# A change to a kernel

A Trainium2 kernel in raw Bass. Each change is traced through the code before it is run; then its result is given, and at the end why.

## The inputs

The reference program's inputs, by name, type and shape:

~~~text
L0_attn_a_x: float32 [8, 512, 128]
L0_attn_a_W_K: float32 [16, 64, 128]
L0_attn_a_W_Q: float32 [16, 64, 128]
L0_attn_a_W_V: float32 [16, 64, 128]
L0_attn_a_W_O: float32 [128, 1024]
L0_attn_b_attn_norm_w: float32 [128]
L0_attn_b_Wq: float32 [128, 1024]
L0_attn_b_Wk: float32 [128, 1024]
L0_attn_b_Wv: float32 [128, 1024]
L0_attn_b_Wo: float32 [1024, 128]
L0_attn_b_attn_out_norm_w: float32 [128]
L0_attn_b_mlp_norm_w: float32 [128]
L0_attn_b_Wgate: float32 [128, 512]
L0_attn_b_Wup: float32 [128, 512]
L0_attn_b_Wdown: float32 [512, 128]
L0_ffn_gamma: float32 [128]
L0_ffn_beta: float32 [128]
L0_ffn_Wr: float32 [128, 8]
L0_ffn_br: float32 [8]
L0_ffn_W1: float32 [8, 128, 512]
L0_ffn_b1: float32 [8, 512]
L0_ffn_W2: float32 [8, 512, 128]
L0_ffn_b2: float32 [8, 128]
~~~

## The kernel

This version passes the check below. Parts that the changes do not touch are left out, as marked.

~~~python
import concourse.bass as bass
from concourse import mybir
# ... lines 3 to 8 stand in the diff
ACT = mybir.ActivationFunctionType
AX = mybir.AxisListType
P = 128
B, T, D = 8, 512, 128
NT = T // P
EPS = 1e-5
START = 8
MASKED = -1e10
HA, DHA = 16, 64
ND = HA * NT
HB, DB = 8, 128
INTER = 512
E, F = 8, 512
FC = F // P
# ... lines 23 to 27 left out
REGION = B * T + BLK
def build_hybrid(nc, x, W_K, W_Q, W_V, W_O, attn_norm_w, Wq, Wk, Wv, Wo, out_norm_w, mlp_norm_w,
                 Wgate, Wup, Wdown, gamma, beta, Wr, br, W1, b1, W2, b2, out):
    root = ExitStack()
    with root:
        def sb(name, shape, dt=f32, at=root):
            return at.enter_context(nc.sbuf_tensor(name, shape, dt))
        def sem(name, at=root):
            if at is root:
                return at.enter_context(nc.semaphore(name))
            handle = nc.alloc_semaphore(name=name)
            at.semaphores.append(handle)
            return handle
        @contextmanager
        def stage():
            with ExitStack() as st:
# ... lines 44 to 46 left out
                nc.all_engine_barrier()
# ... lines 48 to 57 stand in the diff
        Wdown_sb = sb("Wdown_sb", [P, INTER // P, D])
# ... lines 59 to 65 left out
        gamma_col, beta_col, attn_norm_col, out_norm_col, mlp_norm_col = (
# ... lines 67 to 89 left out
        xg = nc.dram_tensor("expert_in", (E * REGION, W), f32, kind="Internal").ap()
# ... lines 91 to 100 stand in the diff
            WV_sb = sb("WV_sb", [P, HA // 2, D], at=st)
            WO_sb = sb("WO_sb", [P, HA * DHA], at=st)
            WOT_sb = sb("WOT_sb", [P, HA // 2, D], at=st)
# ... lines 104 to 108 left out
            s_fill = sem("s_fill")
# ... lines 110 to 115 stand in the diff
            with nc.Block() as block:
                @block.sync
                def _(sp):
# ... lines 119 to 121 left out
                    for b in range(B):
                        sp.dma_start(x_sb[:, b * NT:(b + 1) * NT, :],
# ... lines 124 to 130 stand in the diff
                    sp.dma_start(Wq_sb, Wq.rearrange("d (h k) -> d h k", k=DB)).then_inc(s_lin, 16)
                    sp.dma_start(Wk_sb, Wk.rearrange("d (h k) -> d h k", k=DB)).then_inc(s_lin, 16)
                    sp.dma_start(Wo_sb[:, :, :], Wo.rearrange("(h v) d -> v h d", v=DB)).then_inc(s_lin, 16)
# ... lines 134 to 170 left out
                def _(act):
# ... lines 172 to 177 left out
                    act.dma_start(br_sb[:, :], br.partition_broadcast(P)).then_inc(s_small, 16)
# ... lines 179 to 185 stand in the diff
                            nc.scalar.activation(dst[:, first:first + 3 * step + 1:step, :],
                                                 bank[job % 7][:, :].rearrange("p (h e) -> p h e", e=D),
                                                 ACT.Copy, scale=scale).then_inc(s_evac, 1)
                            job += 1
                @block.tensor
                def _(pe):
                    job = 0
# ... lines 193 to 198 stand in the diff
                        ps = next_bank()
                        for m in range(4):
                            h = k // 2 + 2 * (4 * (k % 2) + m)
                            r = slice(DHA * (h % 2), DHA * (h % 2) + DHA)
                            mm = nc.tensor.matmul(ps[:, m * D:(m + 1) * D], WK_sb[r, h // 2, :], WQ_sb[r, h // 2, :],
                                                  start=True, stop=True)
                        mm.then_inc(s_prod, 1)
                        job += 1
                    pe.wait_ge(s_const, CONSTS)
                    for k in range(2):
                        ps = next_bank()
# ... lines 210 to 215 left out
                    for k in range(4):
                        ps = next_bank()
                        if k == 0:
                            pe.wait_ge(s_evac, 6)
                        for m in range(4):
                            h = k // 2 + 2 * (4 * (k % 2) + m)
                            r = slice(DHA * (h % 2), DHA * (h % 2) + DHA)
                            mm = nc.tensor.matmul(ps[:, m * D:(m + 1) * D], WV_sb[r, h // 2, :], WOT_sb[r, h // 2, :],
                                                  start=True, stop=True)
                        mm.then_inc(s_prod, 1)
                        job += 1
                    pe.wait_ge(s_small, 160)
                    n = E * FC + 5
# ... lines 229 to 234 stand in the diff
            if n >= ring:
                return ring
            return min(ring, per_row + n - max(m for m in range(per_row) if m % ring == n))
# ... lines 238 to 245 stand in the diff
                self.bn = sb(name + "_bn", [P, 2, NT, 6], at=at)
                self.mv = sb(name + "_mv", [P, 2, NT, 2], at=at)
# ... lines 248 to 253 stand in the diff
                    self.sum_sb = sb(name + "_xz", [P, 2, NT, D], at=at)
                if want_htok:
                    self.htok_sb = sb(name + "_htok", [P, 2, NT, D], at=at)
                self.stats = sem(name + "_stats_ready", at)
                self.counted = sem(name + "_stats_counted", at)
                self.moments = sem(name + "_moments_ready", at)
                self.pool_step = sem(name + "_pool_step", at)
                self.rstd = sem(name + "_rstd_ready", at)
                self.xn = sem(name + "_xn_ready", at)
                self.y = sem(name + "_y_ready", at)
# ... lines 264 to 270 stand in the diff
            def dve_stats(self, dve, b, u):
                for t in range(NT):
                    nc.vector.bn_stats(self.bn[:, u, t, :],
                                       self.src[:, bass.ds(b * NT + t, 1), :]).then_inc(self.stats, 1)
                dve.wait_ge(self.stats, START + b * NT + NT)
                dve.sem_inc(self.counted, 1)
                for t in range(NT):
                    nc.vector.bn_aggr(self.mv[:, u, t, :], self.bn[:, u, t, :]).then_inc(self.moments, 1)
# ... lines 279 to 329 left out
            def pool_finish(self, pool, b, u):
# ... lines 331 to 334 left out
                if self.want_htok:
                    nc.gpsimd.tensor_tensor(self.htok_sb[:, u, :, :], self.xn_sb[:, u, :, :],
                                            wn_sb[:, :].unsqueeze(1).to_broadcast([P, NT, D]),
                                            ALU.mult).then_inc(self.htok, 1)
            def pe_transpose(self, pe, b, u):
                pe.wait_ge(self.xn, START + b * NT + NT)
                for t in range(NT):
                    mm = nc.tensor.transpose(self.bankT[:, t * P:(t + 1) * P], self.xn_sb[:, u, t, 0:D], ident[:, :])
# ... lines 343 to 353 stand in the diff
        def each_row(eng, row):
# ... lines 355 to 359 left out
        def is_row(b, which):
            return isinstance(b, int) and b == which
# ... lines 362 to 370 left out
        class Route:
# ... lines 372 to 377 left out
            def __init__(self, name, at, bankR):
                self.bankR = bankR
                self.norm = Ahead(name, at, LN_LN, x_sb, gamma_col, beta_col, in_place=True, bankT=bankR)
                self.logit = sb(name + "_logit", [P, NT, E], f32, at=at)
                self.shifted = sb(name + "_shifted", [P, NT, E], f32, at=at)
                self.ex = sb(name + "_ex", [P, NT, E], f32, at=at)
                self.top = sb(name + "_top", [P, NT, E], f32, at=at)
                self.topid = sb(name + "_topid", [P, NT, E], u32, at=at)
                self.topidf = sb(name + "_topidf", [P, NT, E], f32, at=at)
                self.rmax = sb(name + "_rmax", [P, NT, 1], f32, at=at)
                self.rsum = sb(name + "_rsum", [P, NT, 1], f32, at=at)
                self.rrec = sb(name + "_rrec", [P, NT, 1], f32, at=at)
                self.is_k = sb(name + "_is_k", [P, TOP, NT, E], at=at)
                self.picked = sb(name + "_picked", [P, TOP, NT, E], at=at)
                self.sel = sb(name + "_sel", [P, NT, E], bf16, at=at)
                self.row_sel = sb(name + "_row_sel", [P, E], at=at)
                self.run = sb(name + "_run", [P, E], at=at)
                self.place = sb(name + "_place", [P, NT, E], at=at)
                self.slotf = sb(name + "_slotf", [P, TOP, NT], at=at)
                self.slot = sb(name + "_slot", [P, 2, NT, TOP], i32, at=at)
                self.logits_ready = sem(name + "_logits_ready", at)
                self.shifted_ready = sem(name + "_shifted_ready", at)
                self.ex_ready = sem(name + "_ex_ready", at)
                self.step = sem(name + "_route_step", at)
                self.sel_ready = sem(name + "_sel_ready", at)
                self.run_ready = sem(name + "_run_ready", at)
                self.rank_ready = sem(name + "_rank_ready", at)
                self.slot_ready = sem(name + "_slot_ready", at)
                self.tagged = sem(name + "_tagged", at)
                self.xnT_ready = sem(name + "_xnT_ready", at)
                self.may_scatter = sem(name + "_may_scatter", at)
                self.scattered = [sem(f"{name}_scattered{u}", at) for u in range(2)]
                self.of_dve = (self.shifted_ready, self.step, self.sel_ready, self.run_ready, self.slot_ready,
                               self.tagged, *self.norm.of_dve)
                self.of_pe = (self.logits_ready, self.rank_ready, self.norm.tr)
                self.of_act = (self.ex_ready, self.xnT_ready)
                self.of_pool = self.norm.of_pool
# ... lines 415 to 514 left out
            def pool_scatter(self, pool, b, u, tiles=range(NT)):
                pool.wait_ge(self.slot_ready, START + b + 1)
                pool.wait_ge(self.norm.xn, START + b * NT + NT)
                pool.wait_ge(self.tagged, START + 2 * b + 2)
                pool.sem_inc(self.may_scatter, 1)
                for t in tiles:
                    for k in range(TOP):
                        pool.indirect_dma_start(
# ... lines 523 to 536 stand in the diff
                self.b2_c_ready, self.const_ready = sem("b2_c_ready", at), sem("const_ready", at)
# ... lines 538 to 543 stand in the diff
                for src in (Wq_sb, Wk_sb):
                    for k in range(2):
                        for m in range(4):
                            mm = nc.tensor.transpose(bank[job][:, m * P:(m + 1) * P], src[:, 4 * k + m, :], ident[:, :])
                        mm.then_inc(self.product, 1)
                        job += 1
                pe.wait_ge(self.rb1_ready, E)
                pe.wait_ge(s_big, 96)
                pe.wait_ge(experts.plan_step, 1)
                for e in range(E):
                    for c in range(FC):
                        mm = nc.tensor.matmul(bank[7][0:E, 0:D], self.rb1[:, e, c, :], W2_sb[:, e, c, :],
# ... lines 556 to 558 left out
                for k in range(2):
                    for m in range(4):
                        h = 4 * k + m
                        mm = nc.tensor.matmul(bank[job][:, m * D:(m + 1) * D], self.WqT[:, h, :], self.WkT[:, h, :],
                                              start=True, stop=True)
                    mm.then_inc(self.product, 1)
                    job += 1
                pe.wait_ge(self.c_ready, 1)
                pe.wait_ge(self.b2_c_ready, 1)
                nc.tensor.matmul(bank[7][0:E, 0:D], ones[:, 0:E], self.c[:, :], start=True,
# ... lines 569 to 587 stand in the diff
                for e in range(E):
                    nc.vector.tensor_scalar(self.rb1[:, e, :, e], b1_col[:, e * FC:(e + 1) * FC], 0.0, None,
                                            ALU.max).then_inc(self.rb1_ready, 1)
            def dve(self, dve):
                dve.wait_ge(self.c_done, 1)
                nc.vector.tensor_tensor(self.c[:, :], bank[7][0:E, 0:D], b2_sb[:, :],
                                        ALU.add).then_inc(self.c_ready, 1)
                dve.wait_ge(self.c_ready, 1)
                nc.vector.tensor_tensor(self.b2_c[:, :], b2_sb[:, :], self.c[:, :],
                                        ALU.subtract).then_inc(self.b2_c_ready, 1)
# ... lines 598 to 603 stand in the diff
                                        ALU.add).then_inc(self.const_ready, 1)
                dve.wait_ge(self.const_ready, 1)
# ... lines 606 to 611 stand in the diff
                                          bank[5 + g][:, :].rearrange("p (e d) -> p e d", d=D)
                                          ).then_inc(self.moe_copied, 1)
        class Experts:
            def __init__(self, name, at):
                self.counts = sb(name + "_x_counts", [P, E], at=at)
                self.over = sb(name + "_x_over", [P, E, MAX_BLOCKS], at=at)
                self.nblocks = sb(name + "_x_nblocks", [P, E], at=at)
                self.fillf = sb(name + "_x_fillf", [P, E], at=at)
                self.counted, self.plan_step = sem(name + "_x_counted", at), sem(name + "_x_plan_step", at)
                self.plan_ready = sem(name + "_x_plan_ready", at)
                self.filled = sem(name + "_x_filled", at)
                self.xb = sb(name + "_x_xb", [P, BT, W], at=at)
                self.second = sb(name + "_x_second", [P, BT], at=at)
                self.first = sb(name + "_x_first", [P, BT], at=at)
                self.next_token = sb(name + "_x_next_token", [P, BT], at=at)
                self.this_to = sb(name + "_x_this_to", [P, BT], at=at)
                self.to = sb(name + "_x_to", [P, BT], i32, at=at)
                self.xbT = sb(name + "_x_xbT", [P, BLK], at=at)
                self.hid = sb(name + "_x_hid", [P, FC, BLK], at=at)
                self.yb = sb(name + "_x_yb", [P, BT, D], at=at)
                self.bankX, self.bankH, self.bankY = bank[0], bank[1:1 + FC], bank[1 + FC]
                self.loaded = sem(name + "_x_block_loaded", at)
                self.transposed = sem(name + "_x_block_transposed", at)
                self.xbT_ready = sem(name + "_x_xbT_ready", at)
                self.up_done = [sem(f"{name}_x_up_done{c}", at) for c in range(FC)]
                self.hid_ready = [sem(f"{name}_x_hid_ready{c}", at) for c in range(FC)]
                self.down_done = sem(name + "_x_down_done", at)
                self.y_ready = [sem(f"{name}_x_y_ready{t}", at) for t in range(BT)]
                self.first_ready = sem(name + "_x_first_ready", at)
                self.next_token_ready, self.this_to_ready = sem(name + "_x_next_token_ready", at), sem(name + "_x_this_to_ready", at)
                self.second_known = sem(name + "_x_second_known", at)
                self.to_ready = [sem(f"{name}_x_to_ready{t}", at) for t in range(BT)]
                self.stored = [sem(f"{name}_x_tile_stored{t}", at) for t in range(BT)]
                self.may_store = sem(name + "_x_may_store", at)
                self.name = name
# ... lines 647 to 768 left out
            def pool_work(self, pool):
# ... lines 770 to 779 left out
                for t in range(BT):
# ... lines 781 to 791 stand in the diff
            rowsum = sb("rowsum", [P, 8], at=st)
            rinv = sb("rinv", [P, 8], at=st)
# ... lines 794 to 803 stand in the diff
            prob_ready = sem("a_prob_ready", st)
            rinv_ready = sem("a_rinv_ready", st)
            Vs_ready = sem("a_Vs_ready", st)
            row_done = sem("a_row_done", st)
            x_done = sem("a_x_done", st)
            x_complete = sem("a_x_complete", st)
            ROUTE_STATS, ROUTE_NORM, ROUTE_TR, ROUTE_LOGITS, ROUTE_EXP, ROUTE_RANK = 1, 5, 11, 14, 20, 31
            ROUTE_DVE = {17: route.dve_logit, 18: route.dve_rmax, 19: route.dve_shift, 22: route.dve_top,
# ... lines 812 to 818 stand in the diff
                @block.tensor
                def _(pe):
                    begin(pe, G_done, V_done, scores_ready, row_done, ahead.tr, *route.of_pe)
# ... lines 822 to 841 stand in the diff
                        h, i = step(n)
                        if n == 0:
                            pe.wait_ge(x_done, START + b)
                        pe.wait_ge(prob_ready, START + b * ND + n + 1)
                        pe.wait_ge(Vs_ready, START + b * ND + n + 1)
                        for j in range(i + 1):
                            mm = nc.tensor.matmul(bankO[:, j * D:(j + 1) * D],
                                                  prob[:, h % 2, start[i] + j * P:start[i] + (j + 1) * P],
                                                  Vs[:, n % 8, :], start=(n == 0 and j == 0),
                                                  stop=(h == HA - 1), skip_group_check=True)
                        if n == ND - 1:
# ... lines 853 to 858 stand in the diff
                                for i in range(NT):
                                    V(b, u, 0, i)
                                G(b, u, 1)
                            elif n < ND and n % NT == 0 and n // NT + 1 < HA:
# ... lines 863 to 885 left out
                    pe.wait_ge(G_ready, START + B * HA)
                    pe.wait_ge(V_ready, START + B * NT * 4)
                    folding.pe(pe, experts)
# ... lines 889 to 901 stand in the diff
                        act.wait_ge(Vs_ready, START + b * ND + 4 * NT * max(g - 1, 0))
                        nc.scalar.activation(Vraw[:, g % 2, i, :, :],
                                             bankV[n % 2][:, :].rearrange("p (h e) -> p h e", e=D),
                                             ACT.Copy).then_inc(V_ready, 1)
                    def row(b, u):
                        for n in range(ND):
# ... lines 908 to 926 left out
                            if n == EVAC_AT and not is_row(b, B - 1):
                                ahead.act_evacuate(act, b + 1, 1 - u, xnT_ready)
                    each_row(act, row)
                    route.norm.act_evacuate(act, B - 1, 1, route.xnT_ready)
                    route.act_exp(act, B - 1, 1)
                    folding.act(act)
# ... lines 933 to 950 stand in the diff
                                nc.vector.tensor_reduce(negmax[:, n % 8:n % 8 + 1],
                                                        bankS[n % 3][:, 0:width[i]], AX.X, ALU.max,
                                                        negate=True).then_inc(negmax_ready, 1)
                            if 1 <= n <= ND:
                                m = n - 1
                                dve.wait_ge(prob_ready, START + b * ND + m + 1)
                                nc.vector.reciprocal(rinv[:, m % 8:m % 8 + 1],
                                                     rowsum[:, m % 8:m % 8 + 1]).then_inc(rinv_ready, 1)
                            if n >= 2:
# ... lines 960 to 963 left out
                                nc.vector.tensor_scalar(Vs[:, m % 8, :], Vraw[:, h // 4 % 2, i, h % 4, :],
                                                        rinv[:, m % 8:m % 8 + 1], None,
                                                        ALU.mult).then_inc(Vs_ready, 1)
                            if not is_row(b, 0):
# ... lines 968 to 971 left out
                                if n in ROUTE_DVE:
# ... lines 973 to 978 stand in the diff
                        dve.wait_ge(row_done, START + b + 1)
                        tiles = x_sb[:, bass.ds(b * NT, NT), :]
                        nc.vector.tensor_tensor(tiles, tiles,
                                                bankO[:, :].rearrange("p (t e) -> p t e", e=D),
                                                ALU.add).then_inc(x_done, 1)
# ... lines 984 to 1008 left out
# ... lines 1009 to 1014 stand in the diff
                self.loaded = [sem(f"{name}_rows_loaded{u}", at) for u in range(2)]
                self.added = sem(name + "_experts_added", at)
                self.all_added = sem(name + "_row_added", at)
                self.of_sp = self.loaded
                self.of_dve = (self.added,)
            def load(self, sp, b, u, of=None):
                sp.wait_ge(self.added, START + (b - 1) * TOP * NT)
                for k in range(TOP):
                    first = (b if of is None else of) * T + k * B * T
# ... lines 1024 to 1038 left out
        def combine_stage():
            with stage() as st:
                combine = Combine("c", st)
                with nc.Block() as block:
# ... lines 1043 to 1057 left out
                    def _(act):
                        with act.Fori(0, B) as b:
                            act.wait_ge(combine.added, START + (b + 1) * TOP * NT)
                            act.dma_start(out[bass.ds(b, 1)].rearrange("o (t p) e -> p (o t) e", p=P),
                                          x_sb[:, bass.ds(b * NT, NT), :]).then_inc(s_store, 16)
# ... lines 1063 to 1069 stand in the diff
                G_sb = sb("Gb_sb", [P, 2, HB, T], at=st)
                R_sb = sb("R_sb", [P, GR, 4 * DB], at=st)
                AT_sb = sb("AT_sb", [P, 2, 4, P], at=st)
                o_sb = sb("o_sb", [P, 2, 4, DB], at=st)
# ... lines 1074 to 1079 left out
                xnT_ready = sem("b_xnT_ready", st)
# ... lines 1081 to 1104 left out
                COMBINE_AT, RSTD_AT, NORM_AT, AHEAD_AT = 0, 1, 3, 4
# ... lines 1106 to 1110 left out
                with nc.Block() as block:
                    @block.tensor
                    def _(pe):
# ... lines 1114 to 1122 left out
                            return bankW[k % 2]
# ... lines 1124 to 1139 stand in the diff
                        def scores(b, u, s):
                            i, g = divmod(s, GR)
                            ps = claim(b, ("att", s))
                            pe.wait_ge(proj_ready, START + projected(b, ("G", 4 * g + 3)))
                            nc.tensor.matmul(ps[:, :].rearrange("p (h i) -> p h i", i=P),
# ... lines 1145 to 1173 left out
                        def transposes(b, u, s):
# ... lines 1175 to 1178 left out
                            for m in range(4):
                                mm = nc.tensor.transpose(bank[0][:, m * P:(m + 1) * P], o_sb[:, s % 2, m, :],
                                                         ident[:, :])
                            mm.then_inc(oT_done, 1)
                        def project_out(b, u, s):
# ... lines 1184 to 1187 left out
                            for m in range(4):
                                mm = nc.tensor.matmul(bankZ[:, i * D:(i + 1) * D], oT_sb[:, s % 2, m * P:(m + 1) * P],
                                                      Wo_sb[:, 4 * g + m, :], start=(g == 0 and m == 0),
# ... lines 1191 to 1197 stand in the diff
                            product(bankW[k % 2], 0, use)
# ... lines 1199 to 1296 left out
                    def _(dve):
                        begin(dve, att_ready, o_ready, z_done, *combine.of_dve, *ahead.of_dve)
# ... lines 1299 to 1304 stand in the diff
                                for s in range(NS + 1):
                                    if s < NS:
                                        k = uses.index(("att", s))
                                        dve.wait_ge(att_done, START + b * NS + s + 1)
                                        nc.vector.tensor_tensor(
# ... lines 1310 to 1312 left out
                                            ALU.mult).then_inc(att_ready, 1)
                                    if s == COMBINE_AT:
                                        combine.dve_add(dve, b + 1, 1 - u)
                                        ahead.dve_stats(dve, b + 1, 1 - u)
# ... lines 1317 to 1322 stand in the diff
                                        nc.vector.tensor_tensor(
                                            o_sb[:, r % 2, :, :],
                                            bankOo[r % 2][:, :].rearrange("p (h v) -> p h v", v=DB),
                                            ro[:, r % 2, :, :].to_broadcast([P, 4, DB]),
                                            ALU.mult).then_inc(o_ready, 1)
# ... lines 1328 to 1517 left out
~~~

## The check

Each version is built for the chip and then run in the instruction-level simulator with its race detector on. The run must end, and the outputs must be finite and agree with the reference within bounds. A version can fail by a data race, a semaphore race, a deadlock, NaN or inf, wrong values, a read of memory that it has not written, or a refusal by the build. The simulator fills memory that was never written with NaN and refuses most reads of bytes that still belong to an earlier tile.

## Change 1, to the kernel above

~~~diff
--- before.py
+++ after.py
@@ -3,6 +3,7 @@
 from contextlib import ExitStack, contextmanager
 f32 = mybir.dt.float32
 bf16 = mybir.dt.bfloat16
+f32r = mybir.dt.float32r
 u32 = mybir.dt.uint32
 i32 = mybir.dt.int32
 ALU = mybir.AluOpType
@@ -48,10 +49,8 @@
         bank = [root.enter_context(nc.psum_tensor(f"bank{k}", [P, 512], f32)) for k in range(8)]
         x_sb = sb("x_sb", [P, (B + 1) * NT, D])
         z_sb = sb("z_sb", [P, (B + 1) * NT, D])
-        M_sb = sb("M_sb", [P, HA, D])
-        U_sb = sb("U_sb", [P, HA, D])
-        A_sb = sb("A_sb", [P, HB, D])
-        Wv_sb = sb("Wv_sb", [P, HB * DB])
+        A_hi, A_lo = sb("A_hi", [P, HB, D], f32r), sb("A_lo", [P, HB, D], f32r)
+        Wv_hi, Wv_lo = sb("Wv_hi", [P, HB * DB], f32r), sb("Wv_lo", [P, HB * DB], f32r)
         Wo_sb = sb("Wo_sb", [P, HB, D])
         Wgate_sb = sb("Wgate_sb", [P, INTER])
         Wup_sb = sb("Wup_sb", [P, INTER])
@@ -91,10 +90,14 @@
         yg = nc.dram_tensor("expert_out", (TOP * B * T + BLK, D), f32, kind="Internal").ap()
         s_xload = sem("s_xload")
         Wq_sb, Wk_sb = z_sb[:, 0:HB, :], z_sb[:, HB:2 * HB, :]
+        Wv_sb = z_sb[:, 3 * HB:4 * HB, :].rearrange("p h v -> p (h v)")
         b2_sb = sb("b2_sb", [E, D])
         s_store = sem("s_store")
         s_lin = sem("s_lin")
         s_big = sem("s_big")
+        head_weights = root.enter_context(ExitStack())
+        M_hi, M_lo = (sb("M_" + part, [P, HA, D], f32r, at=head_weights) for part in ("hi", "lo"))
+        U_hi, U_lo = (sb("U_" + part, [P, HA, D], f32r, at=head_weights) for part in ("hi", "lo"))
         with stage() as st:
             WK_sb = sb("WK_sb", [P, HA // 2, D], at=st)
             WQ_sb = sb("WQ_sb", [P, HA // 2, D], at=st)
@@ -110,6 +113,7 @@
             s_const = sem("s_const")
             s_prod = sem("s_prod")
             s_evac = sem("s_evac")
+            s_low = sem("s_low")
             s_rows = sem("s_rows")
             s_cols = sem("s_cols")
             CONSTS = 21
@@ -124,7 +128,7 @@
                                      x[b].rearrange("(t p) e -> p t e", p=P)).then_inc(s_xload, 16)
                     sp.dma_start(W1_sb[:, :, :], W1.rearrange("e h f -> h e f")).then_inc(s_big, 16)
                     sp.dma_start(W2_sb[:, :, :, :], W2.rearrange("e (c f) h -> f e c h", f=P)).then_inc(s_big, 16)
-                    sp.dma_start(Wv_sb[:, :], Wv).then_inc(s_big, 16)
+                    sp.dma_start(Wv_sb, Wv).then_inc(s_big, 16)
                     sp.dma_start(Wgate_sb[:, :], Wgate).then_inc(s_big, 16)
                     sp.dma_start(Wup_sb[:, :], Wup).then_inc(s_big, 16)
                     sp.dma_start(Wdown_sb[:, :, :], Wdown.rearrange("(c f) d -> f c d", f=P)).then_inc(s_big, 16)
@@ -179,7 +183,7 @@
                     act.dma_start(wn_sb[:, :], attn_norm_w.partition_broadcast(P)).then_inc(s_small, 16)
                     job = 0
                     for dst, step, scale in (
-                            (M_sb, 2, DHA ** -0.5), (WOT_sb, 1, 1.0), (U_sb, 2, 1.0)):
+                            (M_hi, 2, DHA ** -0.5), (WOT_sb, 1, 1.0), (U_hi, 2, 1.0)):
                         for k in range(2 * step):
                             first = (k // 2) + step * 4 * (k % 2)
                             act.wait_ge(s_prod, job + 1)
@@ -193,6 +197,7 @@
                     def next_bank():
                         if job >= 7:
                             pe.wait_ge(s_evac, job - 6)
+                            pe.wait_ge(s_low, min(job - 6, 4))
                         return bank[job % 7]
                     pe.wait_ge(s_heads, 64)
                     for k in range(4):
@@ -229,6 +234,16 @@
                     nc.tensor.transpose(bank[7][:, 0:n], rows[:, :], ident[0:n, 0:n]).then_inc(s_rows, 1)
                 @block.vector
                 def _(dve):
+                    for lo, hi, job, scale in ((M_lo, M_hi, 0, DHA ** -0.5), (U_lo, U_hi, 6, 1.0)):
+                        for k in range(4):
+                            first = (k // 2) + 8 * (k % 2)
+                            heads = slice(first, first + 7, 2)
+                            dve.wait_ge(s_evac, job + 1)
+                            nc.vector.scalar_tensor_tensor(
+                                out=lo[:, heads, :], in0=bank[job % 7][:, :].rearrange("p (h e) -> p h e", e=D),
+                                scalar=scale, in1=hi[:, heads, :], op0=ALU.mult,
+                                op1=ALU.subtract).then_inc(s_low, 1)
+                            job += 1
                     dve.wait_ge(s_rows, 1)
                     nc.vector.tensor_copy(cols[:, :], bank[7][:, 0:E * FC + 5]).then_inc(s_cols, 1)
         def uses_ago(n, ring, per_row):
@@ -238,8 +253,8 @@
         LN, LN_LN, RMS = range(3)
         class Ahead:
             def __init__(self, name, at, kind, src, scale, bias, want_sum=False, want_htok=False,
-                         in_place=False, bankT=bank[0]):
-                self.bankT, self.in_place = bankT, in_place
+                         in_place=False, split=False, bankT=bank[0]):
+                self.bankT, self.in_place, self.split = bankT, in_place, split
                 self.kind, self.src, self.scale, self.bias = kind, src, scale, bias
                 self.want_y = kind == LN_LN and not in_place
                 self.want_sum, self.want_htok = want_sum, want_htok
@@ -248,6 +263,9 @@
                 self.power = sb(name + "_power", [P, 2, 8, NT], at=at)
                 self.xn_sb = sb(name + "_xn", [P, 2, NT, W if in_place else D], at=at)
                 self.xnT = sb(name + "_xnT", [P, 2, T], at=at)
+                if split:
+                    self.hi = sb(name + "_xnT_hi", [P, 2, T], f32r, at=at)
+                    self.lo = sb(name + "_xnT_lo", [P, 2, T], f32r, at=at)
                 if self.want_y:
                     self.y_sb = sb(name + "_y", [P, 2, NT, D], at=at)
                 if want_sum:
@@ -264,7 +282,8 @@
                 self.sum = sem(name + "_sum_ready", at)
                 self.htok = sem(name + "_htok_ready", at)
                 self.tr = sem(name + "_transposed", at)
-                self.of_dve = (self.stats, self.moments, self.xn, self.y)
+                self.lo_ready = sem(name + "_lo_ready", at)
+                self.of_dve = (self.stats, self.moments, self.xn, self.y, self.lo_ready)
                 self.of_pool = (self.pool_step, self.rstd, self.sum, self.htok)
             def tiles(self, b, where=None):
                 return (self.src if where is None else where)[:, bass.ds(b * NT, NT), :]
@@ -343,11 +362,21 @@
                 mm.then_inc(self.tr, 1)
             def act_evacuate(self, act, b, u, done):
                 act.wait_ge(self.tr, START + b + 1)
-                if self.bias is not None:
-                    nc.scalar.activation(self.xnT[:, u, :], self.bankT[:, :], ACT.Identity, bias=self.bias,
-                                         scale=self.scale).then_inc(done, 1)
-                else:
-                    nc.scalar.activation(self.xnT[:, u, :], self.bankT[:, :], ACT.Copy, scale=self.scale).then_inc(done, 1)
+                for out in ([self.hi] if self.split else []) + [self.xnT]:
+                    if self.bias is not None:
+                        ins = nc.scalar.activation(out[:, u, :], self.bankT[:, :], ACT.Identity, bias=self.bias,
+                                                   scale=self.scale)
+                    else:
+                        ins = nc.scalar.activation(out[:, u, :], self.bankT[:, :], ACT.Copy, scale=self.scale)
+                ins.then_inc(done, 1)
+            def dve_low(self, dve, b, u, done):
+                dve.wait_ge(done, START + b + 1)
+                nc.vector.tensor_tensor(self.lo[:, u, :], self.xnT[:, u, :], self.hi[:, u, :],
+                                        ALU.subtract).then_inc(self.lo_ready, 1)
+        def matmul3(ps, lhsT_hi, lhsT_lo, rhs_hi, rhs_lo, stop=True):
+            nc.tensor.matmul(ps, lhsT_hi, rhs_hi, start=True, stop=False)
+            nc.tensor.matmul(ps, lhsT_hi, rhs_lo, start=False, stop=False)
+            return nc.tensor.matmul(ps, lhsT_lo, rhs_hi, start=False, stop=stop)
         def begin(eng, *semaphores):
             for s in semaphores:
                 eng.sem_inc(s, START)
@@ -523,14 +552,14 @@
                             xg, bass.IndirectOffsetOnAxis(ap=self.slot[:, u, t, k:k + 1], axis=0),
                             self.norm.xn_sb[:, u, t, :], None).then_inc(self.scattered[u], 16)
         class Folding:
-            def __init__(self, at):
-                self.WqT = sb("WqT_sb", [P, HB, D], at=at)
-                self.WkT = sb("WkT_sb", [P, HB, D], at=at)
+            def __init__(self, at, Vraw):
+                free = Vraw[:, 0, :, :, :].rearrange("p t h d -> p (t h) d")
+                self.WqT, self.WkT = free[:, 0:HB, :], free[:, HB:2 * HB, :]
                 self.rb1 = sb("rb1", [P, E, FC, E], at=at)
                 self.c = sb("c_sb", [E, D], at=at)
                 self.b2_c = sb("b2_c", [E, D], at=at)
                 self.const = sb("const_e", [E, D], at=at)
-                self.diag = sb("const_diag", [E, E, D], at=at)
+                self.diag = z_sb[0:E, 2 * HB:2 * HB + E, :]
                 self.product, self.copied = sem("fold_product", at), sem("fold_copied", at)
                 self.rb1_clear, self.rb1_ready = sem("rb1_clear", at), sem("rb1_ready", at)
                 self.c_done, self.c_ready, self.csum_done = sem("c_done", at), sem("c_ready", at), sem("csum_done", at)
@@ -538,6 +567,7 @@
                 self.diag_ready = sem("diag_ready", at)
                 self.moe_done, self.moe_copied = sem("moe_const_done", at), sem("moe_const_copied", at)
                 self.scaled = sem("Wo_scaled", at)
+                self.Wv_hi_ready, self.low = sem("Wv_hi_ready", at), sem("fold_low", at)
             def pe(self, pe, experts):
                 pe.wait_ge(s_lin, 48)
                 job = 1
@@ -569,19 +599,21 @@
                                  stop=True).then_inc(self.csum_done, 1)
                 pe.wait_ge(self.diag_ready, 1)
                 pe.wait_ge(self.copied, 6)
+                pe.wait_ge(self.low, 2)
                 for g in range(2):
                     nc.tensor.matmul(bank[5 + g][:, :], ones[:, :], self.diag[:, 4 * g:4 * g + 4, :],
                                      start=True, stop=True).then_inc(self.moe_done, 1)
                 pe.wait_ge(self.moe_copied, 2)
             def act(self, act):
                 job = 0
-                for dst in (self.WqT, self.WkT, A_sb):
+                for dst in (self.WqT, self.WkT, A_hi):
                     for k in range(2):
                         act.wait_ge(self.product, job + 1)
                         nc.scalar.activation(dst[:, 4 * k:4 * k + 4, :],
                                              bank[1 + job][:, :].rearrange("p (h e) -> p h e", e=D),
                                              ACT.Copy).then_inc(self.copied, 1)
                         job += 1
+                nc.scalar.activation(Wv_hi[:, :], Wv_sb, ACT.Copy).then_inc(self.Wv_hi_ready, 1)
             def dve_early(self, dve):
                 nc.vector.memset(self.rb1[:, :, :, :], 0.0).then_inc(self.rb1_clear, 1)
                 dve.wait_ge(self.rb1_clear, 1)
@@ -598,6 +630,11 @@
                 dve.wait_ge(s_lin, 48)
                 nc.vector.tensor_scalar(Wo_sb[:, :, :], Wo_sb[:, :, :], out_norm_col, None,
                                         ALU.mult).then_inc(self.scaled, 1)
+                for k in range(2):
+                    four = slice(4 * k, 4 * k + 4)
+                    dve.wait_ge(self.copied, 5 + k)
+                    nc.vector.tensor_tensor(A_lo[:, four, :], bank[5 + k][:, :].rearrange("p (h e) -> p h e", e=D),
+                                            A_hi[:, four, :], ALU.subtract).then_inc(self.low, 1)
                 dve.wait_ge(self.csum_done, 1)
                 dve.wait_ge(self.b2_c_ready, 1)
                 nc.vector.tensor_tensor(self.const[:, :], bank[7][0:E, 0:D], self.b2_c[:, :],
@@ -606,6 +643,8 @@
                 nc.vector.tensor_tensor(self.diag[:, :, :], self.const[:, :].unsqueeze(1).to_broadcast([E, E, D]),
                                         ident[0:E, 0:E].unsqueeze(2).to_broadcast([E, E, D]),
                                         ALU.mult).then_inc(self.diag_ready, 1)
+                dve.wait_ge(self.Wv_hi_ready, 1)
+                nc.vector.tensor_tensor(Wv_lo[:, :], Wv_sb, Wv_hi[:, :], ALU.subtract).then_inc(self.low, 1)
                 for g in range(2):
                     dve.wait_ge(self.moe_done, g + 1)
                     nc.vector.tensor_copy(moe_const[:, 4 * g:4 * g + 4, :],
@@ -781,11 +820,13 @@
                     pool.wait_ge(self.stored[t], end16 + (PRIMED - START))
                     pool.sem_inc(self.may_store, 1)
         with stage() as st:
-            ahead = Ahead("a", st, LN, x_sb, 1.0, None)
+            ahead = Ahead("a", st, LN, x_sb, 1.0, None, split=True)
             width = [P * (i + 1) for i in range(NT)]
             start = [sum(width[:i]) for i in range(NT)]
-            G_sb = sb("G_sb", [P, 2, T], at=st)
+            G_sb = sb("G_sb", [P, 2, T - P], at=st)
+            G_hi, G_lo = sb("G_hi", [P, 2, P], f32r, at=st), sb("G_lo", [P, 2, P], f32r, at=st)
             Vraw = sb("Vraw", [P, 2, NT, 4, D], at=st)
+            folding = Folding(st, Vraw)
             Vs = sb("Vs", [P, 8, D], at=st)
             prob = sb("prob", [P, 2, sum(width)], at=st)
             negmax = sb("negmax", [P, 8], at=st)
@@ -794,10 +835,10 @@
             warm = sb("warm", [P, NT], at=st)
             route = Route("f1", st, bank[0])
             experts = Experts("f1", st)
-            folding = Folding(st)
             bankT, bankO, bankG, bankV, bankS = bank[0], bank[1], bank[2], bank[3:5], bank[5:8]
             xnT_ready = sem("a_xnT_ready", st)
             G_done, G_ready = sem("a_G_done", st), sem("a_G_ready", st)
+            G_hi_ready, G_lo_ready = sem("a_G_hi_ready", st), sem("a_G_lo_ready", st)
             V_done, V_ready = sem("a_V_done", st), sem("a_V_ready", st)
             scores_ready = sem("a_scores_ready", st)
             negmax_ready = sem("a_negmax_ready", st)
@@ -812,7 +853,7 @@
                          23: route.dve_topid, 24: route.dve_ids, 25: route.dve_is_k, 27: route.dve_sel,
                          28: route.dve_row_sel, 33: route.dve_place, 34: route.dve_picked, 35: route.dve_slotf,
                          36: route.dve_slots}
-            STATS_AT, NORM_AT, TR_AT, EVAC_AT = 40, 44, 50, 51
+            STATS_AT, NORM_AT, TR_AT, EVAC_AT, LOW_AT = 40, 44, 50, 51, 54
             def step(n):
                 return n // NT, NT - 1 - n % NT
             with nc.Block() as block:
@@ -822,20 +863,27 @@
                     ahead.pe_transpose(pe, 0, 0)
                     def G(b, u, h):
                         pe.wait_ge(G_ready, START + b * HA + h)
-                        nc.tensor.matmul(bankG[:, :], M_sb[:, h, :], ahead.xnT[:, u, :], start=True,
-                                         stop=True).then_inc(G_done, 1)
+                        pe.wait_ge(G_lo_ready, START + b * HA + h)
+                        matmul3(bankG[:, :], M_hi[:, h, :], M_lo[:, h, :], ahead.hi[:, u, :],
+                                ahead.lo[:, u, :]).then_inc(G_done, 1)
                     def V(b, u, g, i):
                         n = g * NT + i
                         pe.wait_ge(V_ready, START + b * (NT * 4) + n - 1)
-                        nc.tensor.matmul(bankV[n % 2][:, :], ahead.xnT[:, u, i * P:(i + 1) * P],
-                                         U_sb[:, 4 * g:4 * g + 4, :], start=True, stop=True).then_inc(V_done, 1)
+                        tile, four = slice(i * P, (i + 1) * P), slice(4 * g, 4 * g + 4)
+                        matmul3(bankV[n % 2][:, :], ahead.hi[:, u, tile], ahead.lo[:, u, tile], U_hi[:, four, :],
+                                U_lo[:, four, :]).then_inc(V_done, 1)
                     def S(b, u, n):
                         h, i = step(n)
                         pe.wait_ge(G_ready, START + b * HA + h + 1)
                         pe.wait_ge(prob_ready, START + b * ND + n + 1 - uses_ago(n, len(bankS), ND))
                         ps = bankS[n % 3]
-                        nc.tensor.matmul(ps[:, 0:width[i]], G_sb[:, h % 2, i * P:(i + 1) * P],
-                                         ahead.xnT[:, u, 0:width[i]], start=True, stop=False)
+                        if i == NT - 1:
+                            pe.wait_ge(G_lo_ready, START + b * HA + h + 1)
+                            matmul3(ps[:, :], G_hi[:, h % 2, :], G_lo[:, h % 2, :], ahead.hi[:, u, :],
+                                    ahead.lo[:, u, :], stop=False)
+                        else:
+                            nc.tensor.matmul(ps[:, 0:width[i]], G_sb[:, h % 2, i * P:(i + 1) * P],
+                                             ahead.xnT[:, u, 0:width[i]], start=True, stop=False)
                         nc.tensor.matmul(ps[:, i * P:(i + 1) * P], ident_bf[:, :], mask_bf[:, :], start=False,
                                          stop=True).then_inc(scores_ready, 1)
                     def PV(b, u, n):
@@ -853,6 +901,7 @@
                             mm.then_inc(row_done, 1)
                     def row(b, u):
                         pe.wait_ge(xnT_ready, START + b + 1)
+                        pe.wait_ge(ahead.lo_ready, START + b + 1)
                         for n in range(ND + NT):
                             if n == 0:
                                 G(b, u, 0)
@@ -889,13 +938,14 @@
                     experts.pe_work(pe)
                 @block.scalar
                 def _(act):
-                    begin(act, G_ready, V_ready, prob_ready, xnT_ready, *route.of_act)
+                    begin(act, G_ready, G_hi_ready, V_ready, prob_ready, xnT_ready, *route.of_act)
                     nc.scalar.activation(warm[:, :], half[:, :], ACT.Exp)
                     ahead.act_evacuate(act, 0, 0, xnT_ready)
                     def evac_G(b, u, h):
                         act.wait_ge(G_done, START + b * HA + h + 1)
                         act.wait_ge(scores_ready, START + b * ND + NT * (h - 1))
-                        nc.scalar.activation(G_sb[:, h % 2, :], bankG[:, :], ACT.Copy).then_inc(G_ready, 1)
+                        nc.scalar.activation(G_hi[:, h % 2, :], bankG[:, T - P:], ACT.Copy).then_inc(G_hi_ready, 1)
+                        nc.scalar.activation(G_sb[:, h % 2, :], bankG[:, 0:T - P], ACT.Copy).then_inc(G_ready, 1)
                     def evac_V(b, u, g, i):
                         n = g * NT + i
                         act.wait_ge(V_done, START + b * (NT * 4) + n + 1)
@@ -933,18 +983,28 @@
                     experts.act_work(act)
                 @block.vector
                 def _(dve):
-                    begin(dve, negmax_ready, rinv_ready, Vs_ready, x_done, *ahead.of_dve, *route.of_dve)
+                    begin(dve, negmax_ready, G_lo_ready, rinv_ready, Vs_ready, x_done, *ahead.of_dve, *route.of_dve)
                     route.dve_begin(dve)
                     folding.dve_early(dve)
                     dve.wait_ge(s_xload, 16 * B)
                     ahead.dve_stats(dve, 0, 0)
                     ahead.dve_normalise(dve, 0, 0)
+                    ahead.dve_low(dve, 0, 0, xnT_ready)
+                    def low_G(b, u, h):
+                        dve.wait_ge(G_hi_ready, START + b * HA + h + 1)
+                        nc.vector.tensor_tensor(G_lo[:, h % 2, :], bankG[:, T - P:], G_hi[:, h % 2, :],
+                                                ALU.subtract).then_inc(G_lo_ready, 1)
                     def route_stats(b, u):
                         dve.wait_ge(x_done, START + b + 1)
                         dve.sem_inc(x_complete, 1)
                         route.norm.dve_stats(dve, b, u)
                     def row(b, u):
                         for n in range(ND + 2):
+                            if n == 0:
+                                low_G(b, u, 0)
+                                low_G(b, u, 1)
+                            elif n < ND and n % NT == 0 and n // NT + 1 < HA:
+                                low_G(b, u, n // NT + 1)
                             if n < ND:
                                 h, i = step(n)
                                 dve.wait_ge(scores_ready, START + b * ND + n + 1)
@@ -973,6 +1033,8 @@
                                     ROUTE_DVE[n](dve, b - 1, 1 - u)
                             if n == STATS_AT and not is_row(b, B - 1):
                                 ahead.dve_stats(dve, b + 1, 1 - u)
+                            if n == LOW_AT and not is_row(b, B - 1):
+                                ahead.dve_low(dve, b + 1, 1 - u, xnT_ready)
                             if n == NORM_AT and not is_row(b, B - 1):
                                 dve.wait_ge(row_done, START + b)
                                 ahead.dve_normalise(dve, b + 1, 1 - u)
@@ -1009,6 +1071,7 @@
                 def _(sp):
                     experts.sp_fill(sp, route)
                     experts.sp_work(sp)
+        head_weights.close()
         class Combine:
             def __init__(self, name, at):
                 self.rows = sb(name + "_crows", [P, 2, TOP, NT, D], at=at)
@@ -1063,7 +1126,7 @@
                         act.wait_ge(s_store, 16 * B)
         def linear_attention_stage():
             with stage() as st:
-                ahead = Ahead("b", st, LN_LN, x_sb, attn_norm_col, None, want_htok=True)
+                ahead = Ahead("b", st, LN_LN, x_sb, attn_norm_col, None, want_htok=True, split=True)
                 GR = 2
                 NS = NT * GR
                 V_sb = sb("V_sb", [P, NT, HB * DB], at=st)
@@ -1124,16 +1187,17 @@
                         def product(ps, u, use):
                             if use[0] == "v":
                                 _, i, g = use
-                                mm = nc.tensor.matmul(ps[:, :], ahead.xnT[:, u, i * P:(i + 1) * P],
-                                                      Wv_sb[:, g * 512:(g + 1) * 512], start=True, stop=True)
+                                tile, four = slice(i * P, (i + 1) * P), slice(g * 512, (g + 1) * 512)
+                                mm = matmul3(ps[:, :], ahead.hi[:, u, tile], ahead.lo[:, u, tile], Wv_hi[:, four],
+                                             Wv_lo[:, four])
                             else:
-                                mm = nc.tensor.matmul(ps[:, :], A_sb[:, use[1], :], ahead.xnT[:, u, :], start=True,
-                                                      stop=True)
+                                mm = matmul3(ps[:, :], A_hi[:, use[1], :], A_lo[:, use[1], :], ahead.hi[:, u, :],
+                                             ahead.lo[:, u, :])
                             mm.then_inc(proj_done, 1)
                         def project(b, u, use):
                             if use[0] == "next":
                                 if use[1] == 0:
-                                    pe.wait_ge(xnT_ready, START + b + 2)
+                                    pe.wait_ge(ahead.lo_ready, START + b + 2)
                                 product(claim(b, use), 1 - u, early[use[1]])
                             else:
                                 product(claim(b, use), u, use)
@@ -1191,7 +1255,7 @@
                                                       stop=(g == GR - 1 and m == 3))
                             if s == NS - 1:
                                 mm.then_inc(row_done, 1)
-                        pe.wait_ge(xnT_ready, START + 1)
+                        pe.wait_ge(ahead.lo_ready, START + 1)
                         for k, use in enumerate(early):
                             if k >= 2:
                                 pe.wait_ge(proj_ready, START + k - 1)
@@ -1299,6 +1363,7 @@
                         combine.dve_add(dve, 0, 0)
                         ahead.dve_stats(dve, 0, 0)
                         ahead.dve_normalise(dve, 0, 0)
+                        ahead.dve_low(dve, 0, 0, xnT_ready)
                         with dve.Fori(0, B // 2) as pair:
                             for u in range(2):
                                 b = pair * 2 + u
@@ -1317,6 +1382,8 @@
                                     if s == NORM_AT:
                                         dve.wait_ge(row_done, START + b)
                                         ahead.dve_normalise(dve, b + 1, 1 - u)
+                                    if s == AHEAD_AT + 1:
+                                        ahead.dve_low(dve, b + 1, 1 - u, xnT_ready)
                                     if s >= 1:
                                         r = s - 1
                                         dve.wait_ge(root_ready, START + b * NS + r + 1)
~~~

### Trace

1. Hunks in order.
- Adds dtype `f32r`.
- `M_sb`, `U_sb`, `A_sb`, `Wv_sb` give way to f32r pairs `A_hi/A_lo`, `Wv_hi/Wv_lo`, and `M_hi/M_lo`, `U_hi/U_lo` under `head_weights`. `Wv_sb` becomes `z_sb[:, 24:32, :]`.
- First stage: new `s_low`; ScalarE evacuates into `M_hi`, `U_hi`; `next_bank` also waits on `s_low`; VectorE forms `M_lo`, `U_lo` from `bank[job % 7]`.
- `Ahead`: `split`, `hi`, `lo`, `lo_ready`, a double evacuation, `dve_low`. New helper `matmul3`.
- `Folding`: `WqT`/`WkT` alias `Vraw[:, 0]`; `diag` aliases `z_sb[0:8, 16:24]`; new `Wv_hi_ready`, `low`; `A_lo` comes from `bank[5 + k]`; `Wv_lo`.
- Attention stage: `G_sb` shrinks to 384 columns; new `G_hi`, `G_lo`, `G_hi_ready`, `G_lo_ready`, `LOW_AT = 54`; `G`, `V`, `S` use `matmul3`; `evac_G` makes two reads of `bankG`; VectorE's `low_G` reads `bankG`.
- `head_weights.close()`; the linear stage uses `matmul3` and waits on `ahead.lo_ready`.

2. Legality at build. New forms: ScalarE and VectorE writing f32r into SBUF, VectorE reading f32r, f32r matmul operands. f32r is a 4-byte type, so alignment holds. The Trainium skill, "DMA: Bandwidth & Descriptors", states that a DMA into a float32r destination always casts and needs GpSimd. The changed DMA `sp.dma_start(Wv_sb, Wv)` lands in f32 `z_sb`, so it does not cast. Each new VectorE instruction has at most one PSUM input (`in0=bank[...]` with `in1=hi` in SBUF), and both SBUF inputs of `dve_low` start at partition 0. In `matmul3` all four operands are f32r and outputs are 512 columns, one bank. Whether the builder refuses an f32r output on these engines, the Trainium skill does not say. The SBUF total cannot be formed, since the allocation lines 59 to 89 are left out.

3. First stage, banks. ScalarE jobs: 0..3 `M_hi` (banks 0..3), 4..5 `WOT_sb` (banks 4, 5), 6..9 `U_hi` (banks 6, 0, 1, 2). Does VectorE read a bank while ScalarE does? VectorE job 0 waits `s_evac >= 1`, after ScalarE finished bank 0; ScalarE moves to bank 1. U jobs 6..9 wait `s_evac >= 7..10`. Does TensorE overwrite before VectorE reads? Job 7 (bank 0) waits `s_low >= min(1, 4) = 1`, job 8 waits 2, job 9 waits 3; these are VectorE's reads of banks 0, 1, 2. Heads: `first` = 0, 8, 1, 9 on both engines; `slice(first, first + 7, 2)` equals `first:first + 3*2 + 1:2`. No cycle: `s_low` 1..4 need only jobs 0..3. The `rows` transpose uses bank 7, outside the ring. This stage closes on `pe.wait_ge(s_low, min(job - 6, 4))`.

4. `act_evacuate` and `dve_low`. ScalarE writes `hi`, then `xnT`, and only the second carries `then_inc(done, 1)`. `dve_low` waits `done >= START + b + 1` (9 for b = 0) and reads SBUF only, so it does not touch `bankT`. Both writes come from ScalarE's queue, `hi` first. TensorE's `row` waits `lo_ready >= START + b + 1`; `lo_ready` is in `of_dve`, so it begins at 8 and reaches 9 after the prologue `dve_low`. For row b + 1, `EVAC_AT = 51` precedes `LOW_AT = 54`; values 10 for b = 0 and 16 for b = 6 match `START + (b+1) + 1`, counted as 8 + 1 + 1 and 8 + 7 + 1.

5. `bankG`, row 0, head 0. TensorE waits `G_ready >= 8` and `G_lo_ready >= 8`, both met by `begin`, and writes bank 2; `G_done` becomes 9. ScalarE `evac_G` waits `G_done >= 9`, then issues:
- `activation(G_hi[:, 0, :], bankG[:, T - P:], ACT.Copy).then_inc(G_hi_ready, 1)`, columns 384..511;
- `activation(G_sb[:, 0, :], bankG[:, 0:T - P], ACT.Copy).then_inc(G_ready, 1)`, columns 0..383.
VectorE `low_G(0, 0, 0)` has one wait, `dve.wait_ge(G_hi_ready, START + b * HA + h + 1)` = 9, then reads `bankG[:, T - P:]`.

6. Is VectorE's read of bank 2 ordered against ScalarE's second read? `G_hi_ready` rises when the first activation completes. The second activation has no wait of its own and follows directly on ScalarE's queue. `low_G` does not wait on `G_ready`. VectorE's earlier waits: `dve_low` on `xnT_ready >= 9`, raised before `evac_G`; nothing printed in its `row` at n = 0 precedes `low_G`. So VectorE is released at the moment ScalarE begins columns 0..383, and the two engines read bank 2 on all 128 partitions together. The Trainium skill, "PSUM — Partial Sum Buffer", states that any two engines on one bank × quadrant collide, a ScalarE read against a VectorE read included, and at disjoint columns as well; colliding readers mostly get wrong data. No line separates them: this is a PSUM bank conflict.

7. Repeats. `low_G(0, 0, 1)` follows at once, waits `G_hi_ready >= 10`, and meets the same overlap. A middle trip, b = 3, n = 20, h = 6: wait 8 + 48 + 7 = 63; earlier VectorE waits on `scores_ready`, up to n = 19, do not cover head 6. Last trip, b = 7, n = 56, h = 15: wait 8 + 112 + 16 = 136. The overwrite side is sound: `G(h)` waits for both `G_ready` and `G_lo_ready` of head h − 1. The write of `G_lo[:, h % 2]` against `S` of head h − 2: `G_hi_ready` comes after `act.wait_ge(scores_ready, START + b*ND + NT*(h - 1))`, which covers it.

8. Deadlock at n = 0? VectorE needs `G_hi_ready` for h = 1, which needs `G(1)`, which needs `G_lo_ready >= 9` from `low_G(0)`, already issued. TensorE prints `G(b, u, 0)`, the `V` calls, `G(b, u, 1)` before any `S`. `V` for i = 2, 3 needs `evac_V`, whose wait `Vs_ready >= START + b*ND` is met by the previous row. ScalarE's order in `row` (lines 908 to 926) is left out.

9. Folding. `WqT`/`WkT` in `Vraw[:, 0]` (16 slots of 128): ScalarE writes after `product`, which TensorE raises after its row loop; the last reader of `Vraw[:, 0]` is VectorE's `Vs` for heads 8..11 of row 7, and TensorE's `PV` waited on `Vs_ready` up to the end. Banks 5, 6: VectorE reads after `copied >= 5, 6`; TensorE rewrites after `low >= 2`. `diag_ready` follows both `A_lo` instructions, and the third `low` increment comes later on the same queue. `Wv_hi`: ScalarE's read of `Wv_sb` follows `product >= 6`, raised after `pe.wait_ge(s_big, 96)`. `z_sb` ranges 0:16, 16:24, 24:32 are disjoint.

10. Linear stage. `lo_ready` implies `xnT_ready`, since `dve_low` waits on it; `START + 1` and `START + b + 2` match. The positions of the evacuation against `AHEAD_AT + 1` lie in lines left out.

11. Weighing. The first stage closes. The earliest printed fault is in step 6: two engines on `bankG` with no semaphore between ScalarE's second activation and VectorE's `low_G`, unordered on every schedule, first at row 0, head 0. A refusal over f32r or space would come earlier but no printed line shows one. The forecast is a data race of the PSUM bank kind; a pass would need a detector that ignores read against read at disjoint columns.

Verdict before the run: it fails with a data race (chance of passing: 22 in 100).

### Result

The version failed with a data race.

~~~text
PsumBankConflict: PSUM bank conflict (core 0): DVE READ(bank2) and the earlier Activation READ(bank2) both use PSUM bank 2, partitions 0-31, and nothing orders them: the earlier instruction is Activation instruction #25 and engine DVE is only synchronized with Activation instructions through #24.
Prior Instruction I-4217 : ACT Activation out=[dt.float32@G_sb_set:[[768, 128], [1, 384]]] in=[dt.float32@bank2_set:[[512, 128], [1, 384]], 0, 1, 0] func=ActivationFunctionType.Copy  update:S[a_G_ready]++1
Current Instruction I-5898 : DVE TensorTensor wait:S[a_G_hi_ready]>=9 out=[dt.float32r@G_lo_set:[[256, 128], [1, 128]]] in=[dt.float32@bank2_set+384:[[512, 128], [1, 128]], dt.float32r@G_hi_set:[[256, 128], [1, 128]]] op=AluOpType.subtract  update:S[a_G_lo_ready]++1
~~~

## Trying a fix

Step 6 found this. I-4217 is `evac_G`'s second Copy, Activation #25, reading 384 columns of bank 2 into `G_sb`. I-5898 is `low_G`, reading from column 384 after `a_G_hi_ready` >= 9, which covers only #24. `low_G` must also wait for that head's `G_ready`.

~~~diff
--- before.py
+++ after.py
@@ -993,4 +993,5 @@
                     def low_G(b, u, h):
                         dve.wait_ge(G_hi_ready, START + b * HA + h + 1)
+                        dve.wait_ge(G_ready, START + b * HA + h + 1)
                         nc.vector.tensor_tensor(G_lo[:, h % 2, :], bankG[:, T - P:], G_hi[:, h % 2, :],
                                                 ALU.subtract).then_inc(G_lo_ready, 1)
~~~

`G_ready` reaches `START + b * HA + h + 1` when the second Copy of that head completes, so both ScalarE reads precede VectorE's. The next `G` already waits for `G_lo_ready`, so no later read overlaps. The two Copies have no wait between them, which adds no dependency cycle. The remaining risk is a fault that this one hid, in the left-out ScalarE row order, the linear stage or the numerical bounds; a pass is more likely. Chance of passing: 77 in 100.

The patched version passed the check.

The run confirms that the patched version ends with outputs within bounds and no reported race in the simulator; it was not run on a chip. The patch cures the fault. It gives up only the overlap of `low_G` with ScalarE's second read of that head, which was the conflict. `G_ready` already implies `G_hi_ready`, so the older wait is now redundant. No other printed place needs this repair.

## Why change 1 failed

The deciding rule is in the Trainium skill, "PSUM — Partial Sum Buffer": two engines may not use one bank × quadrant at once, reads against reads and disjoint columns included. That page reports error 1004 and mostly wrong data for colliding readers, so on a chip the run would end with that error, and probably with wrong data, when the two reads overlap.

Before the change, `evac_G` read `bankG` with a single activation that raised `G_ready`, and TensorE's `G` waited on that semaphore before writing the bank again.

The trace in hindsight. Steps 5 and 6 decided it and hold. Step 2 left f32r outputs and SBUF space open; the build accepted both. Steps 8 and 10 rested in part on left-out lines, and step 9's first claim assumed the order of `PV` calls there; the patched version leaves those lines unchanged and runs to the end. The trace named no second fault, and the run showed none.

To carry over. When a change adds a second engine reading a PSUM bank, check that each of its accesses is ordered, one way or the other and directly or through a chain of waits, against every access of the other engine to the same bank × quadrant, even when both only read and the columns are disjoint. A wait on the first of two reads does not cover the second.
